# A change to a kernel

A Trainium2 kernel in raw Bass. Each change is traced through the code before it is run; then its result is given, and at the end why.

## The inputs

From the reference program:

~~~python
kernel_name = 'mk_decoder_postln_d1_seqx_r4_e9d6dc'
~~~

The reference program's inputs, by name, type and shape:

~~~text
x: float32 [8, 112, 256]
ctx_1024: float32 [8, 375, 256]
L0_attn_qkv_w: float32 [768, 256]
L0_attn_qkv_b: float32 [768]
L0_attn_proj_w: float32 [256, 256]
L0_attn_proj_b: float32 [256]
L0_xattn_ln_gamma: float32 [256]
L0_xattn_ln_beta: float32 [256]
L0_xattn_w_q: float32 [256, 1024]
L0_xattn_w_kv: float32 [256, 2048]
L0_xattn_w_out: float32 [1024, 256]
L0_xattn_b_out: float32 [256]
L0_xattn_gate: float32 [1]
L0_ffn_gate_w: float32 [256, 8]
L0_ffn_ew1: float32 [8, 256, 512]
L0_ffn_ew2: float32 [8, 256, 512]
L0_ffn_ew3: float32 [8, 512, 256]
L0_ffn_sw1: float32 [256, 512]
L0_ffn_sw2: float32 [256, 512]
L0_ffn_sw3: float32 [512, 256]
~~~

## The kernel

This version passes the check below. Parts that the changes do not touch are left out, as marked.

~~~python
from contextlib import ExitStack
import numpy as np
import concourse.bass as bass
from concourse import mybir
F32 = mybir.dt.float32
F32R = mybir.dt.float32r
U32 = mybir.dt.uint32
I32 = mybir.dt.int32
F16 = mybir.dt.float16
BF16 = mybir.dt.bfloat16
ALU = mybir.AluOpType
ACT = mybir.ActivationFunctionType
X = mybir.AxisListType.X
B, N, D = 8, 112, 256
P = 128
KD = D // P
H, HD = 16, 16
CH, CHD = 16, 64
INNER = CH * CHD
SK, ST = 375, 3
SKT = SK // ST
SKP = SK + 1
PAIRS = CH // 2
EXP = 8
HID = 2 * D
MH = HID // P
TOK = B * N
HALF = TOK // 2
VS = HD + 2
VW = VS + HD
EPS = 1e-5
SELF_SCALE = float(HD) ** -0.5
CROSS_SCALE = float(CHD) ** -0.5
WK = KD * HID
WE = 2 * 3 * WK
TILES = (2 * TOK + EXP * (P - 1)) // P
OVER = TILES - EXP
MORE = TOK // P - 1
SLOTS = TILES * P
XW = D + 2
TB = 6
X_SCALE = 2.0 ** 10
CHUNKS = 3 * (EXP + 1)
LATE = CHUNKS - 3 * (B - 1)
P_SCALE = 2.0 ** 14
FILLS = ["QA", "QB", "KA", "KB", "S0", "S1", "S2", "S3", "T0", "T1", "O0", "T2", "T3", "O1",
         "OT", "PJ", "NT", "R0", "R1", "Q0", "Q1"]
LAST_READ = {
    "QA": ("qk_stacked_t", 4, 0), "QB": ("qk_stacked_t", 4, 1), "KA": ("qk_stacked_t", 4, 2),
    "KB": ("qk_stacked_t", 4, 3),
    "S0": ("e_ready", 4, 0), "S1": ("e_ready", 4, 1), "S2": ("e_ready", 4, 2), "S3": ("e_ready", 4, 3),
    "T0": ("pt_lo", 4, 0), "T1": ("pt_lo", 4, 1), "T2": ("pt_lo", 4, 2), "T3": ("pt_lo", 4, 3),
    "O0": ("o_summed", 2, 0), "O1": ("o_summed", 2, 1), "OT": ("ot_lo", 1, 0),
    "PJ": ("res1", 1, 0),
    "NT": ("xnt_hi_ready", 2, 1), "R0": ("q_rows", 2, 0), "R1": ("q_rows", 2, 1), "Q0": ("qt_lo", 2, 0), "Q1": ("qt_lo", 2, 1),
}
# ... lines 57 to 65 stand in the diff
    return len(FILLS) * b + FILLS.index(name) + 1
def v_no(name, b):
    return len(V_FILLS) * b + V_FILLS.index(name) + 1
def v_before_output(b):
    return v_no("V02", b + 1) if not isinstance(b, int) or b + 1 < B else v_no("V12", b)
class Signals:
    def __init__(self, nc, ctx, block):
        self.nc, self.ctx, self.block, self.sems = nc, ctx, block, {}
    def __getitem__(self, name):
        if name not in self.sems:
            self.sems[name] = self.nc.alloc_semaphore(name=self.block + "_" + name)
        return self.sems[name]
    def clear(self):
        handles = list(self.sems.values())
        self.nc.clear_and_free_semaphores(handles)
        self.held = [self.nc.alloc_semaphore(name=f"{self.block}_held{i}", num=h.num) for i, h in enumerate(handles)]
    def release(self):
        for h in self.held:
            self.nc.release_semaphore(h)
def later(count):
    return not isinstance(count, int) or count > 0
def product(eng, out, lhs, rhs, start=True, stop=True, **kw):
    (lh, ll), (rh, rl) = lhs, rhs
    eng.matmul(out, ll, rh, start=start, stop=False, **kw)
    eng.matmul(out, lh, rl, start=False, stop=False, **kw)
    return eng.matmul(out, lh, rh, start=False, stop=stop, **kw)
def split_pair(nc, ctx, name, shape):
    return tuple(ctx.enter_context(nc.sbuf_tensor(f"{name}_{part}", shape, F32R)) for part in ("hi", "lo"))
def half_pair(nc, ctx, name, shape):
    return tuple(ctx.enter_context(nc.sbuf_tensor(f"{name}_{part}", shape, F16)) for part in ("hi", "lo"))
def product_over_width(pe, out, lhs, w, cols):
    for k in range(KD):
        last = product(pe, out, tuple(t[:, k, :] for t in lhs), tuple(t[:, k, cols] for t in w),
                       start=k == 0, stop=k == KD - 1)
    return last
def preparation_block(nc, sg, A, ident, consts, weights, qk_rot, v_all, v_cols):
    w_k, w_v, w_q, w_o, w_proj = weights
    with ExitStack() as ctx:
        def sb(name, shape, dt=F32):
            return ctx.enter_context(nc.sbuf_tensor(name, shape, dt))
        w_qkv = split_pair(nc, ctx, "w_qkv", [P, KD, 3 * D])
        raw = sb("raw", [P, 8, D])
        rope_sb = sb("rope_sb", [N, 2, HD])
        bias_qkv = sb("bias_qkv", [N, 3 * D])
        x_in = sb("x_in", [N, B, D])
        xt = [split_pair(nc, ctx, f"xt{i}", [P, KD, N]) for i in range(2)]
        qk = sb("qk", [N, 2, 2 * D])
        sin_part = sb("sin_part", [N, 2, 2 * D])
        ps_w = ctx.enter_context(nc.psum_tensor("ps_w", [P, 2, 512], F32))
        ps_x = ctx.enter_context(nc.psum_tensor("ps_x", [P, 2, 512], F32))
        ps_qk = ctx.enter_context(nc.psum_tensor("ps_qk", [P, 2, 512], F32))
        ps_v = ctx.enter_context(nc.psum_tensor("ps_v", [P, 2, 512], F32))
        plain = [(w_o, A["w_out"]), (w_k, A["w_kv"][:, 0:INNER]), (w_v, A["w_kv"][:, INNER:2 * INNER]), (w_q, A["w_q"])]
        plain_raw = [sb(f"plain_raw{i}", [P, 2048]) for i in range(4)]
        ctx_all = sb("ctx_all", [SKT, B * ST, D])
        ctx_sum = sb("ctx_sum", [SKT, B])
        v_abs = sb("v_abs", [N, 4, D])
        v_sum = sb("v_sum", [N, 2])
        heads, hw = 2 * H, HD // 2
        def plain_parts(i, half):
            (hi_w, lo_w), _ = plain[i]
            cols = slice(1024 * half, 1024 * half + 1024)
            return (lo_w[:, :, :].rearrange("p k n -> p (k n)")[:, cols], plain_raw[i][:, cols],
                    hi_w[:, :, :].rearrange("p k n -> p (k n)")[:, cols].bitcast(F32))
        block = ctx.enter_context(nc.Block())
        @block.sync
        def _(sp):
            sp.dma_start(raw[:, 0:6, :], A["qkv_w"].rearrange("(o p) d -> p o d", p=P)).then_inc(sg["raw0"], 16)
            def load_x(i, entries):
                sp.dma_start(x_in[:, entries, :], A["x"][entries].rearrange("b n d -> n b d")).then_inc(sg[f"x_loaded{i}"], 16)
            def load_plain(i):
                src = plain[i][1].rearrange("(k p) n -> p k n", p=P)
                sp.dma_start(plain_raw[i][:, :].rearrange("p (k n) -> p k n", k=src.shape[1]), src)\
                    .then_inc(sg[f"plain{i}"], 16)
            load_x(0, slice(0, 2))
            load_plain(2)
            load_x(1, slice(2, B))
            for i in (0, 1, 3):
                load_plain(i)
# ... lines 145 to 341 left out
def attention_block(nc, sg, A, x2_all, ident, consts, weights, qk_rot, v_all, raw, ffn_sg, w_max, gw_raw, xs, v_cols):
# ... lines 343 to 345 left out
    with ExitStack() as ctx:
# ... lines 347 to 398 left out
        def bank(name):
            if name[0] == "C":
                return ps_a[:, FILLS.index({"C0": "PJ", "C1": "NT"}[name]) % 2, :]
# ... lines 402 to 420 left out
        def _(sp):
            def entry(b):
# ... lines 423 to 440 left out
                if later(b):
                    sp.wait_ge(sg["a_full"], fill_no("OT", b - 1))
# ... lines 443 to 465 left out
        def _(pool):
# ... lines 467 to 506 left out
            def iteration(b, more):
                for s in range(PAIRS):
                    if more and s == 0:
                        for i, r in ((0, 0), (0, 1), (1, 0)):
                            stack_lo(b + 1, i, r)
                    if more and s == 6:
                        rsqrt(rstd[:, 1:2], mv[:, 1, :], "n2", b + 2)
                    normalise(b, s)
                    if more and s == 5:
                        rsqrt(rstd[:, 0:1], mv[:, 0, :], "n1", b + 2)
                    if more and s == 1:
                        residual(b + 1)
                    if more and s == 6:
# ... lines 520 to 525 left out
        def _(act):
            def hi(dst, src):
                return act.activation(dst, src, ACT.Copy)
            def v_hi(b):
                if later(b):
                    act.wait_ge(sg["a_full"], fill_no("O1", b - 1))
# ... lines 532 to 555 left out
            def self_pt(b, i):
# ... lines 557 to 559 left out
                elif later(b):
                    act.wait_ge(sg["a_full"], fill_no("O1", b - 1))
# ... lines 562 to 564 left out
            def ot_hi(b):
                if not later(b):
                    act.wait_ge(sg["o_scaling"], 1)
                act.wait_ge(sg["a_full"], fill_no("OT", b))
                act.activation(ot[0][:, :, :].rearrange("p k n -> p (k n)"), bank("OT")[:, 0:KD * N], ACT.Copy,
# ... lines 570 to 596 left out
            def k_hi(b, p):
                act.wait_ge(sg["k_full"], PAIRS * b + p + 1)
                if later(PAIRS * b + p - 1):
                    act.wait_ge(sg["s_full"], PAIRS * b + p - 1)
                hi(kt[0][:, p % 2, :], ps_k).then_inc(sg["kt_hi"], 1)
            def v_hi_cross(b, f):
                q, t = int(f[1]), int(f[2])
                act.wait_ge(sg["v_full"], v_no(f, b))
                if later(PAIRS * (b - 1) + 4 * q + 4):
                    act.wait_ge(sg["pv_full"], PAIRS * (b - 1) + 4 * q + 4)
                else:
                    act.wait_ge(sg["v_scaling"], 9)
                act.activation(v[0][:, q, t, :], ps_v[0:SKT, :], ACT.Copy, scale=v_scale[0:SKT, 0:1]).then_inc(sg["v_hi"], 1)
            def exps(b, s):
                act.wait_ge(sg["c_neg_ready"], PAIRS * b + s + 1)
                if later(PAIRS * b + s - 1):
                    act.wait_ge(sg["t_full"], PAIRS * b + s - 1)
                for h in range(2):
                    act.activation(probs[:, s % 2, h, :], ps_s[0:N, h, 0:SK], ACT.Exp, bias=c_neg[:, s % 2, h:h + 1],
                                   accum_out=c_sum[:, s % 2, h:h + 1]).then_inc(sg["c_exp"], 1)
            def cpt_hi(b, s):
                act.wait_ge(sg["t_full"], PAIRS * b + s + 1)
                if later(PAIRS * b + s):
                    act.wait_ge(sg["pv_full"], PAIRS * b + s)
                act.activation(cpt[0][:, :, :, :].rearrange("p h t n -> p h (t n)"), ps_t[0:SKT, :, 0:ST * N], ACT.Copy,
                               scale=P_SCALE).then_inc(sg["cpt_hi"], 1)
            def o_hi(b, s):
                act.wait_ge(sg["pv_full"], PAIRS * b + s + 1)
                if later(b):
                    act.wait_ge(sg["wo_full"], b)
                hi(oct_[0][:, s, :], ps_pv).then_inc(sg["oct_hi"], 1)
            def fill_hi(b, f):
                if f in ("QA", "QB", "KA", "KB"):
                    stacked_t(b, f)
                elif f[0] == "S":
                    self_exp(b, int(f[1]))
                elif f[0] == "T":
                    self_pt(b, int(f[1]))
                elif f[0] == "C":
                    ctx_hi(b, int(f[1]))
                elif f == "OT":
                    ot_hi(b)
                elif f == "NT":
                    xn_affine(b)
                elif f[0] == "R":
                    q_copy(b, int(f[1]))
                elif f[0] == "Q":
                    q_hi(b, int(f[1]))
            stack_hi(0)
            for f in ("QA", "QB", "KA", "KB"):
                fill_hi(0, f)
            v_hi(0)
            for f in ("S0", "S1", "S2", "S3"):
                fill_hi(0, f)
            fill_hi(0, "T0")
            fill_hi(0, "T1")
            act.wait_ge(sg["zeroed"], 6)
            fill_hi(0, "C0")
            fill_hi(0, "C1")
            fill_hi(0, "T2")
            fill_hi(0, "T3")
            k_hi(0, 0)
            v_hi_cross(0, "V00")
            v_hi_cross(0, "V01")
            fill_hi(0, "OT")
            k_hi(0, 1)
            v_hi_cross(0, "V02")
            fill_hi(0, "NT")
            xn_hi(0)
            v_hi_cross(0, "V10")
            fill_hi(0, "R0")
            fill_hi(0, "R1")
            fill_hi(0, "Q0")
            fill_hi(0, "Q1")
            def iteration(b, more):
                for s in range(PAIRS):
                    def place(n):
                        if more:
                            for f in FILL_AT.get((s, n), ()):
# ... lines 676 to 699 stand in the diff
                        v_hi(b + 1)
                    if s not in (1, 6):
                        place(3)
                    if s == 6:
                        pass
                    elif s >= 2:
                        o_hi(b, s - 2)
                    elif later(b):
                        o_hi(b - 1, s + 6)
                    if s == 1:
                        place(3)
                    if s >= 1:
                        cpt_hi(b, s - 1)
                    elif later(b):
                        cpt_hi(b - 1, 7)
                    place(4)
            iterations(act, iteration)
            o_hi(B - 1, 6)
            cpt_hi(B - 1, 7)
            o_hi(B - 1, 7)
        @block.vector
        def _(dve):
            def lo(dst, src, part):
                return dve.tensor_tensor(dst, src, part.bitcast(F32), ALU.subtract)
            def moments(src, st, mean_var, tag, count):
                dve.bn_stats(st, src).then_inc(sg[tag + "_stats"], 1)
                dve.wait_ge(sg[tag + "_stats"], count)
                dve.nop(nofuse=True)
                dve.bn_aggr(mean_var, st).then_inc(sg[tag + "_aggr"], 1)
                dve.wait_ge(sg[tag + "_aggr"], count)
                dve.tensor_scalar(mean_var[:, 1:2], mean_var[:, 1:2], EPS, None, ALU.add).then_inc(sg[tag + "_var"], 1)
            def norm(src, dst, mean_var, rs, tag, count):
                dve.wait_ge(sg[tag + "_rstd"], count)
                return dve.tensor_scalar(dst, src, mean_var[:, 0:1], rs, ALU.subtract, ALU.mult)
            def stack_lo(b):
                dve.wait_ge(sg["qk_hi"], 4 * b + 4)
                lo(stack[:, 1, :, 1, 2:4, :].bitcast(F32R), qk_src(b, 1, 1),
                   stack[:, 1, :, 1, 0:1, :].bitcast(F32R).to_broadcast([N, B, 2, HD])).then_inc(sg["k_lo"], 1)
            def v_split(b):
                dve.wait_ge(sg["v_self_hi"], b + 1)
                dve.scalar_tensor_tensor(v_self[:, :, :, VS:VW], v_heads(b), v_scale[0:N, 1:2], v_self[:, :, :, 0:HD],
                                         op0=ALU.mult, op1=ALU.subtract).then_inc(sg["v_self_lo"], 1)
            def self_max(b, f):
                src = bank(f"S{f}")[0:N, 0:4 * N].rearrange("p (a n) -> p a n", a=4)
                dve.wait_ge(sg["a_full"], fill_no(f"S{f}", b))
                dve.tensor_reduce(s_neg[:, f, :], src, X, ALU.max, negate=True).then_inc(sg["s_neg_ready"], 1)
            def self_pt(b, i):
                dve.wait_ge(sg["pt_hi"], 4 * b + i + 1)
                dst = slice(4 * (i % 2), 4 * (i % 2) + 4)
                dve.scalar_tensor_tensor(pt[1][:, dst, :].rearrange("p a n -> p (a n)"), bank(f"T{i}")[0:N, 0:4 * N], P_SCALE,
                                         pt[0][:, dst, :].rearrange("p a n -> p (a n)"), op0=ALU.mult, op1=ALU.subtract)\
                    .then_inc(sg["pt_lo"], 1)
            def o_norm(b, i):
                dve.wait_ge(sg["a_full"], fill_no(f"O{i}", b))
                src = bank(f"O{i}")[0:N, 0:8 * VW].rearrange("p (r b w) -> p r b w", r=2, w=VW)
                if later(2 * b + i):
                    dve.wait_ge(sg["o_normed"], 2 * b + i)
                dve.reciprocal(s_rcp[:, :, :], src[:, :, :, HD]).then_inc(sg["s_rcp_ready"], 1)
                dve.tensor_copy(o_sum[:, :, :, :], src[:, :, :, VS:VW]).then_inc(sg["o_part"], 1)
                dve.wait_ge(sg["o_part"], 2 * b + i + 1)
                dve.tensor_tensor(o_sum[:, :, :, :], o_sum[:, :, :, :], src[:, :, :, 0:HD], ALU.add).then_inc(sg["o_summed"], 1)
                dve.wait_ge(sg["o_summed"], 2 * b + i + 1)
                dve.wait_ge(sg["s_rcp_ready"], 2 * b + i + 1)
                if later(16 * b):
                    dve.wait_ge(sg["o_stored"], 16 * b)
                out = o_self[:, :, :].rearrange("p (r b) w -> p r b w", r=2)[:, :, 4 * i:4 * i + 4, :]
                dve.tensor_tensor(out, o_sum[:, :, :, :], s_rcp[:, :, :].unsqueeze(3).to_broadcast([N, 2, 4, HD]),
                                  ALU.mult).then_inc(sg["o_normed"], 1)
            def ot_lo(b):
                if not later(b):
                    dve.wait_ge(sg["o_scaling"], 1)
                dve.wait_ge(sg["ot_hi"], b + 1)
                dve.scalar_tensor_tensor(ot[1][:, :, :].rearrange("p k n -> p (k n)"), bank("OT")[:, 0:KD * N], o_scale[:, 0:1],
                                         ot[0][:, :, :].rearrange("p k n -> p (k n)").bitcast(F32), op0=ALU.mult, op1=ALU.subtract)\
                    .then_inc(sg["ot_lo"], 1)
            def ctx_lo(b, k):
                dve.wait_ge(sg["ctxt_hi"], 2 * b + k + 1)
                lo(ctxt[1][:, k, 0:SK], ctx_bank(b, k)[:, 0:SK], ctxt[0][:, k, 0:SK]).then_inc(sg["ctxt_lo"], 1)
            def residual_moments(b):
                dve.wait_ge(sg["a_full"], fill_no("PJ", b))
                dve.wait_ge(sg["x_res_ready"], b + 1)
                dve.tensor_tensor(res[:, :], bank("PJ")[0:N, 0:D], x_res[:, :], ALU.add).then_inc(sg["res1"], 1)
# ... lines 782 to 805 left out
            def v_lo_cross(b, f):
                q, t = int(f[1]), int(f[2])
                dve.wait_ge(sg["v_hi"], v_no(f, b))
                dve.scalar_tensor_tensor(v[1][:, q, t, :], ps_v[0:SKT, :], v_scale[0:SKT, 0:1], v[0][:, q, t, :],
                                         op0=ALU.mult, op1=ALU.subtract).then_inc(sg["v_lo"], 1)
# ... lines 811 to 832 left out
            def fill_lo(b, f):
                if f[0] == "S":
                    self_max(b, int(f[1]))
                elif f[0] == "T":
                    self_pt(b, int(f[1]))
                elif f[0] == "O" and f != "OT":
                    o_norm(b, int(f[1]))
                elif f[0] == "C":
                    ctx_lo(b, int(f[1]))
                elif f == "OT":
                    ot_lo(b)
                elif f == "PJ":
                    residual_moments(b)
                elif f == "NT":
                    xnt_split(b)
                elif f in ("Q0", "Q1"):
                    q_lo(b, int(f[1]))
            def chunk_max(q):
                dve.wait_ge(sg["chunk_loaded"], 16 * q + 16)
                dve.tensor_reduce(w_max[:, bass.ds(q, 1)], chunk[:, :], X, ALU.max, apply_absolute_value=True)\
                    .then_inc(sg["chunk_max"], 1)
            dve.wait_ge(sg["v_scale_full"], 1)
            dve.reduce_max(v_row[:, :], ps_v[0:3, 0:P], X).then_inc(sg["v_scaling"], 1)
            dve.wait_ge(sg["v_scaling"], 1)
            dve.tensor_scalar(v_row[:, :], v_row[:, :], 2.0 ** -50, None, ALU.max).then_inc(sg["v_scaling"], 1)
            dve.wait_ge(sg["v_scaling"], 2)
            dve.wait_ge(sg["masked"], 1)
            dve.tensor_tensor(v_row[:, :].bitcast(I32), v_row[:, :].bitcast(I32), v_mask[0:3, 0:1].bitcast(I32), ALU.bitwise_and)\
                .then_inc(sg["v_scaling"], 1)
            stack_lo(0)
            dve.wait_ge(sg["v_scale_full"], 2)
            dve.tensor_copy(v_pow[:, :], ps_v[:, P:P + 3]).then_inc(sg["v_scaling"], 1)
            dve.wait_ge(sg["v_scaling"], 4)
            dve.tensor_tensor(v_pow[:, 1:2], v_pow[:, 0:1], v_pow[:, 1:2], ALU.mult).then_inc(sg["v_scaling"], 1)
            dve.tensor_scalar(o_scale[:, :], v_pow[:, 2:3], 2.0 ** -13, None, ALU.mult).then_inc(sg["o_scaling"], 1)
            dve.wait_ge(sg["v_scaling"], 5)
            dve.tensor_tensor(v_scale[:, :].bitcast(I32), v_pow[:, 1:3].bitcast(I32), v_mask[:, :].bitcast(I32), ALU.bitwise_xor)\
                .then_inc(sg["v_scaling"], 1)
            dve.tensor_scalar(gate_v[:, :], gate[:, 0:1], 2.0 ** -27, None, ALU.mult).then_inc(sg["v_scaling"], 1)
            dve.wait_ge(sg["v_scaling"], 7)
            dve.tensor_scalar(v_scale[:, :], v_scale[:, :], 2.0 ** 12, None, ALU.mult).then_inc(sg["v_scaling"], 1)
            dve.tensor_tensor(gate_v[:, :], gate_v[:, :], v_pow[0:N, 1:2], ALU.mult).then_inc(sg["v_scaling"], 1)
            for f in ("S0", "S1", "S2", "S3"):
                fill_lo(0, f)
            v_split(0)
            fill_lo(0, "T0")
            fill_lo(0, "T1")
            dve.wait_ge(sg["zeroed"], 6)
            fill_lo(0, "C0")
            fill_lo(0, "C1")
            fill_lo(0, "O0")
            fill_lo(0, "T2")
            fill_lo(0, "T3")
            k_lo(0, 0)
            fill_lo(0, "O1")
            v_lo_cross(0, "V00")
            v_lo_cross(0, "V01")
            fill_lo(0, "OT")
            fill_lo(0, "PJ")
            x1_moments(0)
            xn_norm(0)
            k_lo(0, 1)
            v_lo_cross(0, "V02")
            fill_lo(0, "NT")
            v_lo_cross(0, "V10")
            fill_lo(0, "Q0")
            fill_lo(0, "Q1")
            def iteration(b, more):
                for s in range(PAIRS):
                    def place(n):
                        if more:
                            for f in FILL_AT.get((s, n), ()):
                                fill_lo(b + 1, f)
                    lo_first = s in (5, 6) or (s == 1 and later(b)) or (not more and s >= 5)
                    if lo_first:
                        late_cpt_lo(b, s)
                    if more and s == 6:
                        x1_moments(b + 1)
                    maxima(b, s)
                    if more and s == 6:
                        xn_norm(b + 1)
                    if s == 2:
# ... lines 915 to 940 stand in the diff
                        v_split(b + 1)
                    if s == 1 and later(b):
                        o_lo(b - 1, s + 6)
                    if s != 6:
                        place(3)
                    if s >= 2 and s != 6:
                        o_lo(b, s - 2)
                    elif s == 0 and later(b):
                        o_lo(b - 1, s + 6)
                    if more and s == 3:
                        chunk_max(3 * b + 1)
                    place(4)
                    if s == 2 and later(b):
                        x2_norm(b - 1)
                    if more and s == 7:
                        chunk_max(3 * b + 2)
                    if not more and s >= PAIRS - LATE:
                        chunk_max(3 * b + s - PAIRS + LATE)
            iterations(dve, iteration)
            cpt_lo(B - 1, 6)
            o_lo(B - 1, 6)
            cpt_lo(B - 1, 7)
            o_lo(B - 1, 7)
            x2_moments(B - 1)
            x2_norm(B - 1)
            dve.wait_ge(sg["x2_ready"], B)
        @block.tensor
        def _(pe):
            def free(name, b):
                i = FILLS.index(name)
                if name in ("PJ", "NT"):
                    pe.wait_ge(sg["ctxt_lo"], 2 * b + 1 + (name == "NT"))
                if i >= 2:
                    signal, per, which = LAST_READ[FILLS[i - 2]]
                    pe.wait_ge(sg[signal], per * b + which + 1)
                else:
                    last = [f for j, f in enumerate(FILLS) if j % 2 == i][-1]
                    signal, per, which = LAST_READ[last]
                    if later(b):
                        pe.wait_ge(sg[signal], per * (b - 1) + which + 1)
            def stacked_transpose(b, f):
                i, half = ("Q", "K").index(f[0]), ("A", "B").index(f[1])
                pe.wait_ge(sg["qk_lo"], 3 * b + 2 + i)
                if i:
                    pe.wait_ge(sg["k_lo"], b + 1)
                free(f, b)
                for j in range(4):
                    c = i * 1024 + (4 * half + j) * P
                    last = pe.transpose(bank(f)[:, j * N:(j + 1) * N], work[0:N, c:c + P], ident[0:N, 0:N])
                last.then_inc(sg["a_full"], 1)
            def self_scores(b, f):
                pe.wait_ge(sg["qk_stacked_t"], 4 * b + 4)
                free(f"S{f}", b)
                r = slice(64 * (f % 2), 64 * (f % 2) + 64)
                for j in range(4):
                    pr = 4 * (f // 2) + j
                    last = pe.matmul(bank(f"S{f}")[0:N, j * N:(j + 1) * N], qk_t[0][r, pr, :], qk_t[1][r, pr, :],
                                     start=True, stop=True)
                last.then_inc(sg["a_full"], 1)
            def self_pt(b, i):
                pe.wait_ge(sg["e_ready"], 4 * b + i + 1)
                free(f"T{i}", b)
                for j in range(4):
                    last = pe.transpose(bank(f"T{i}")[0:N, j * N:(j + 1) * N], e_self[:, 4 * i + j, :], ident[0:N, 0:N])
                last.then_inc(sg["a_full"], 1)
            def self_out(b, i):
                pe.wait_ge(sg["pt_lo"], 4 * b + 2 * i + 2)
                pe.wait_ge(sg["v_self_lo"], b + 1)
                if i == 0 and not later(b):
                    pe.wait_ge(sg["zeroed"], 4)
                free(f"O{i}", b)
                for j in range(8):
                    bb, r = 4 * i + j % 4, j // 4
                    out = bank(f"O{i}")[0:N, j * VW:(j + 1) * VW]
                    pe.matmul(out, pt[0][:, j, :], v_self[:, bb, r, :], start=True, stop=False)
                    last = pe.matmul(out[:, 0:VS], pt[1][:, j, :], v_self[:, bb, r, 0:VS], start=False, stop=True)
                last.then_inc(sg["a_full"], 1)
            def o_transpose(b):
                pe.wait_ge(sg["o_rows_loaded"], 16 * (b + 1))
                free("OT", b)
                for k in range(KD):
                    last = pe.transpose(bank("OT")[:, k * N:(k + 1) * N], o_rows[:, k * P:(k + 1) * P], ident[0:N, 0:N])
                last.then_inc(sg["a_full"], 1)
            def ctx_transpose(b, k):
                pe.wait_ge(sg["ctx_loaded"], 16 * (b + 1))
                if later(b):
                    if k == 0:
                        pe.wait_ge(sg["o_summed"], 2 * b + 2)
                    else:
                        pe.wait_ge(sg["ot_lo"], b + 1)
                for t in range(ST):
                    last = pe.transpose(ctx_bank(b, k)[:, t * SKT:(t + 1) * SKT], ctx_raw[:, t, k * P:(k + 1) * P],
                                        ident[0:SKT, 0:SKT])
                last.then_inc(sg["c_full"], 1)
            def out_project(b):
                pe.wait_ge(sg["ot_lo"], b + 1)
                free("PJ", b)
                product_over_width(pe, bank("PJ")[0:N, 0:D], ot, w_proj, slice(0, D)).then_inc(sg["a_full"], 1)
            def xn_transpose(b):
                pe.wait_ge(sg["xn_ready"], b + 1)
                free("NT", b)
                for k in range(KD):
                    last = pe.transpose(bank("NT")[:, k * N:(k + 1) * N], xn[:, k * P:(k + 1) * P], ident[0:N, 0:N])
                last.then_inc(sg["a_full"], 1)
            def q_project(b, i):
                pe.wait_ge(sg["xnt_lo_ready"], b + 1)
                free(f"R{i}", b)
                product_over_width(pe, bank(f"R{i}")[0:N, :], xnt, w_q, slice(512 * i, 512 * i + 512)).then_inc(sg["a_full"], 1)
            def q_transpose(b, i):
                pe.wait_ge(sg["q_rows"], 2 * b + i + 1)
                free(f"Q{i}", b)
                for j in range(4):
                    last = pe.transpose(bank(f"Q{i}")[:, j * N:(j + 1) * N], q_rows[:, i, j * P:(j + 1) * P], ident[0:N, 0:N])
                last.then_inc(sg["a_full"], 1)
            def k_project(b, p):
                pe.wait_ge(sg["ctxt_lo"], 2 * b + 2)
                if later(PAIRS * b + p):
                    pe.wait_ge(sg["kt_lo"], PAIRS * b + p)
                if later(PAIRS * b + p - 4):
                    pe.wait_ge(sg["oct_lo"], PAIRS * b + p - 4)
                m = slice(p * P, (p + 1) * P)
                for k in range(KD):
                    last = product(pe, ps_k, tuple(t[:, k, m] for t in w_k), tuple(t[:, k, :] for t in ctxt),
                                   start=k == 0, stop=k == KD - 1)
                last.then_inc(sg["k_full"], 1)
            def v_project(b, f):
                q, t = int(f[1]), int(f[2])
                if f == "V10" and later(b):
                    pe.wait_ge(sg["res2"], b)
                if later(v_no(f, b) - 1):
                    pe.wait_ge(sg["v_lo"], v_no(f, b) - 1)
                rows = slice(t * SKT, (t + 1) * SKT)
                for k in range(KD):
                    last = product(pe, ps_v[0:SKT, :], tuple(c[:, k, rows] for c in ctxt),
                                   tuple(w[:, k, 512 * q:512 * q + 512] for w in w_v), start=k == 0, stop=k == KD - 1)
                last.then_inc(sg["v_full"], 1)
            def scores(b, s):
                pe.wait_ge(sg["qt_lo"], 2 * b + 2)
                pe.wait_ge(sg["kt_lo"], PAIRS * b + s + 1)
                if later(2 * (PAIRS * b + s)):
                    pe.wait_ge(sg["c_exp"], 2 * (PAIRS * b + s))
                for h in range(2):
                    r = slice(64 * h, 64 * h + 64)
                    last = product(pe, ps_s[0:N, h, 0:SKP], tuple(t[r, s, :] for t in qt),
                                   tuple(t[r, s % 2, :] for t in kt))
                last.then_inc(sg["s_full"], 1)
            def p_transpose(b, s):
                pe.wait_ge(sg["p_normed"], PAIRS * b + s + 1)
                if later(PAIRS * b + s):
                    pe.wait_ge(sg["cpt_lo"], PAIRS * b + s)
                for h in range(2):
                    for t in range(ST):
                        last = pe.transpose(ps_t[0:SKT, h, t * N:(t + 1) * N],
                                            probs[:, s % 2, h, t * SKT:(t + 1) * SKT], ident[0:N, 0:N])
                last.then_inc(sg["t_full"], 1)
            def pv(b, s, k_done):
                pe.wait_ge(sg["cpt_lo"], PAIRS * b + s + 1)
                pe.wait_ge(sg["v_lo"], v_no("V02" if s < 4 else "V12", b))
                pe.wait_ge(sg["kt_lo"], k_done)
                if later(PAIRS * b + s):
                    pe.wait_ge(sg["oct_lo"], PAIRS * b + s)
                for t in range(ST):
                    for n, (a, w) in enumerate(((1, 0), (0, 1), (0, 0))):
                        for h in range(2):
                            at = (s % 4) * P + h * CHD
                            last = pe.matmul(ps_pv[h * CHD:(h + 1) * CHD, :], v[a][:, s // 4, t, at:at + CHD], cpt[w][:, h, t, :],
                                             start=t == 0 and n == 0, stop=t == ST - 1 and n == 2)
                last.then_inc(sg["pv_full"], 1)
            def cross_out(b, pairs=range(PAIRS)):
                if 0 in pairs:
                    pe.wait_ge(sg["v_lo"], v_before_output(b))
                pe.wait_ge(sg["oct_lo"], PAIRS * b + pairs[-1] + 1)
                for k in pairs:
                    last = product(pe, ps_v[0:N, 0:D], tuple(t[:, k, :] for t in oct_), tuple(t[:, k, :] for t in w_o),
                                   start=k == 0, stop=k == PAIRS - 1)
                if PAIRS - 1 in pairs:
                    last.then_inc(sg["wo_full"], 1)
            def fill(b, f):
                if f in ("QA", "QB", "KA", "KB"):
                    stacked_transpose(b, f)
                elif f[0] == "S":
                    self_scores(b, int(f[1]))
                elif f[0] == "T":
                    self_pt(b, int(f[1]))
                elif f == "OT":
                    o_transpose(b)
                elif f[0] == "O":
                    self_out(b, int(f[1]))
                elif f in ("C0", "C1"):
                    ctx_transpose(b, int(f[1]))
                elif f == "PJ":
                    out_project(b)
                elif f == "NT":
                    xn_transpose(b)
                elif f[0] == "R":
                    q_project(b, int(f[1]))
                else:
                    q_transpose(b, int(f[1]))
            pe.transpose(ps_v[0:3, 0:P], v_cols[:, :], ident[:, :]).then_inc(sg["v_scale_full"], 1)
            fill(0, "QA")
            fill(0, "QB")
            pe.wait_ge(sg["v_scaling"], 3)
            pe.transpose(ps_v[:, P:P + 3], v_row[:, :].to_broadcast([3, P]), ident[0:3, 0:3]).then_inc(sg["v_scale_full"], 1)
            for f in FILLS[2:FILLS.index("T1") + 1] + ["C0", "C1", "O0", "T2"]:
                fill(0, f)
            pe.wait_ge(sg["v_scaling"], 4)
            k_project(0, 0)
            fill(0, "T3")
            fill(0, "O1")
            v_project(0, "V00")
            v_project(0, "V01")
            fill(0, "OT")
            fill(0, "PJ")
            k_project(0, 1)
            v_project(0, "V02")
            fill(0, "NT")
            v_project(0, "V10")
            for f in ("R0", "R1", "Q0", "Q1"):
                fill(0, f)
            def iteration(b, more):
                for s in range(PAIRS):
                    def place(n):
                        if more:
                            for f in FILL_AT.get((s, n), ()):
                                fill(b + 1, f)
# ... lines 1166 to 1179 stand in the diff
                        p_transpose(b, s - 1)
                    elif later(b):
                        p_transpose(b - 1, 7)
                    if s == 2 and v_here(b, s, more):
                        v_project(b, V_AT[s])
                    place(3)
                    if s >= 2:
                        pv(b, s - 2, k_done)
                    elif s < 2 and later(b):
                        pv(b - 1, s + 6, k_done)
                    place(4)
            iterations(pe, iteration)
            p_transpose(B - 1, 7)
            pv(B - 1, 6, PAIRS * B)
            cross_out(B - 1, range(0, 6))
            pv(B - 1, 7, PAIRS * B)
            cross_out(B - 1, range(6, PAIRS))
def ffn_block(nc, sg, A, x2_all, ident, store, w_max, gw_raw, xs, out):
    with ExitStack() as ctx:
        def sb(name, shape, dt=F32):
            return ctx.enter_context(nc.sbuf_tensor(name, shape, dt))
        def pair(name, shape):
            return tuple(sb(f"{name}_{part}", shape, F16) for part in ("hi", "lo"))
        acc = nc.dram_tensor("moe_sum", (TOK + P, D), F32).ap()
        w_sh = pair("w_sh", [P, 3 * WK])
        w_ex = sb("w_ex", [P, EXP * WE], F16)
        spare = sb("spare", [P, 2, 3 * WK])
        raw = [store[:, :, :].rearrange("p b c -> p (b c)")[:, 0:3 * WK], spare[:, 0, :], spare[:, 1, :]]
        rows = w_ex[0:N, (EXP - 2) * WE:].bitcast(F32)[:, 0:2 * B * XW].rearrange("p (c b d) -> p c b d", c=2, b=B)
        y_out = store[0:N, :, :].rearrange("p b c -> p (b c)")[:, 0:B * D].rearrange("p (b d) -> p b d", b=B)
        m_cols = sb("m_cols", [P, 4])
        m_row = sb("m_row", [4, 1])
        inf_row = sb("inf_row", [4, 1])
        inf_col = sb("inf_col", [P, 4])
        p_cols = sb("p_cols", [P, 4])
        s_cols = sb("s_cols", [P, 4])
        unscale = sb("unscale", [P, 4])
        c_gate = sb("c_gate", [P, 1])
        c_y = sb("c_y", [P, 1])
        x2t = pair("x2t", [P, KD, TOK])
        gw = pair("gw", [P, KD, EXP])
        logits = sb("logits", [N, B, EXP])
        top = sb("top", [N, B, 8])
        top_i = sb("top_i", [N, B, 8], U32)
        top_f = sb("top_f", [N, B, 2])
        gap = sb("gap", [N, B])
        gap_e = sb("gap_e", [N, B])
        w_top = sb("w_top", [N, 2, B])
        eid = sb("eid", [N, EXP])
        pick = sb("pick", [N, 2, B * EXP])
        chosen = sb("chosen", [N, B, EXP], BF16)
        below = sb("below", [N, N])
        below16 = sb("below16", [N, N], BF16)
        ones16 = sb("ones16", [N, N], BF16)
        steps = sb("steps", [N, EXP, MORE])
        earlier = sb("earlier", [N, EXP, EXP])
        first = sb("first", [N, EXP])
        tile_no = sb("tile_no", [1, OVER, EXP])
        spill = sb("spill", [N, EXP, MORE])
        tiles = sb("tiles", [N, EXP])
        mix = sb("mix", [N, EXP, EXP])
        base = sb("base", [N, EXP])
        home = sb("home", [N, EXP])
        shift_e = sb("shift_e", [N, EXP])
        tiles_end = sb("tiles_end", [1, EXP])
        slot_e = sb("slot_e", [N, B * EXP])
        slot_pick = sb("slot_pick", [N, 2, B * EXP])
        slot_f = sb("slot_f", [N, 2 * B])
        slot = sb("slot", [N, 2 * B], U32)
        over_e = sb("over_e", [1, OVER, EXP])
        over_n = sb("over_n", [1, OVER])
        over_at = sb("over_at", [1, OVER], I32)
        s_act = sb("s_act", [P, 2, 512])
        g = sb("g", [P, 2, 512])
        gsh = pair("gsh", [P, MH, TOK])
        xs_in = sb("xs_in", [P, TB, XW])
        xst = pair("xst", [P, 2, KD * P])
        late = gsh[0][:, :, :].rearrange("p m n -> p (m n)")
        gt = [late[:, i * 2 * MH * P:(i + 1) * 2 * MH * P].rearrange("p (j c) -> p j c", j=2) for i in range(2)]
        y_sb = late[:, 4 * MH * P:].bitcast(F32).rearrange("p (j d) -> p j d", j=3)
# ... lines 1260 to 1821 left out
~~~

## The check

Each version is built for the chip and then run in the instruction-level simulator with its race detector on. The run must end, and the outputs must be finite and agree with the reference within bounds. A version can fail by a data race, a semaphore race, a deadlock, NaN or inf, wrong values, a read of memory that it has not written, or a refusal by the build. The simulator fills memory that was never written with NaN and refuses most reads of bytes that still belong to an earlier tile. The race detector takes semaphore waits and drains, with what follows from them, as order. Queue order serves between TensorE's matmuls and transposes, except in the row-tile case below; on another engine it does not order a compute instruction's write after an earlier compute instruction's read, whatever the distance. It also counts as data races, when nothing orders them, two engines on one PSUM bank and 32-partition quadrant, reads included; two matmuls from different row tiles of one tiling mode into one bank and quadrant; and two Pool instructions in which different Q7 cores both read or both write the same 16 partitions, the cores being counted from each operand's start partition. A wait on an engine's compute instruction covers its earlier compute instructions. Most reads of SBUF or PSUM bytes last written under another tensor's name are refused, padding included.

## Change 1, to the kernel above

~~~diff
--- before.py
+++ after.py
@@ -57,9 +57,10 @@
 V_FILLS = ["V00", "V01", "V02", "V10", "V11", "V12"]
 FILL_AT = {(0, 2): ["QA"], (0, 3): ["QB"], (0, 4): ["KA"], (1, 0): ["KB"], (1, 3): ["S0", "S1"],
            (2, 1): ["S2", "S3"], (2, 3): ["T0"], (2, 4): ["T1"], (3, 1): ["O0", "T2"],
-           (3, 2): ["T3"], (3, 4): ["O1"], (5, 1): ["OT", "C0"], (5, 3): ["C1", "PJ"],
+           (3, 2): ["T3"], (4, 0): ["O1"], (5, 1): ["OT", "C0"], (5, 3): ["C1", "PJ"],
            (6, 3): ["NT"], (7, 1): ["R0", "R1"], (7, 2): ["Q0", "Q1"]}
 V_AT = {0: "V02", 2: "V10", 3: "V11", 4: "V12", 6: "V00", 7: "V01"}
+V_FIRST = (3, 6)
 def v_here(b, s, more):
     return s in V_AT and (s < 6 or more) and (later(b) or s not in (0, 2))
 def fill_no(name, b):
@@ -676,24 +677,26 @@
                                 fill_hi(b + 1, f)
                     if more and s == 0:
                         stack_hi(b + 1)
-                    if s == 2:
+                    if s == 2 or s in V_FIRST:
                         exps(b, s)
                     place(0)
+                    if s in V_FIRST and v_here(b, s, more):
+                        v_hi_cross(b if s < 6 else b + 1, V_AT[s])
                     if s + 2 < PAIRS:
                         k_hi(b, s + 2)
                     elif more:
                         k_hi(b + 1, s + 2 - PAIRS)
-                    if s in (3, 7):
+                    if s == 7:
                         exps(b, s)
                     place(1)
-                    if s not in (2, 3, 7):
+                    if s not in (2, 7) and s not in V_FIRST:
                         exps(b, s)
                     if s == 6:
                         place(3)
                         o_hi(b, s - 2)
                         if more:
                             xn_hi(b + 1)
-                    if v_here(b, s, more):
+                    if s not in V_FIRST and v_here(b, s, more):
                         v_hi_cross(b if s < 6 else b + 1, V_AT[s])
                     place(2)
                     if more and s == 0:
@@ -915,26 +918,25 @@
                         place(0)
                     if not lo_first and (s >= 2 or later(b)):
                         late_cpt_lo(b, s)
-                    if s == 2:
-                        place(1)
-                    else:
+                    if s != 2:
                         place(0)
+                    if s in V_FIRST and v_here(b, s, more):
+                        v_lo_cross(b if s < 6 else b + 1, V_AT[s])
                     if s + 2 < PAIRS:
                         k_lo(b, s + 2)
                     elif more:
                         k_lo(b + 1, s + 2 - PAIRS)
                     if more and s == 0:
                         stack_lo(b + 1)
-                    if s != 2:
-                        place(1)
                     if s == 2 and later(b):
                         x2_moments(b - 1)
+                    place(1)
                     if more and s == 2:
                         chunk_max(3 * b)
                     if s == 6:
                         o_lo(b, s - 2)
                         place(3)
-                    if v_here(b, s, more):
+                    if s not in V_FIRST and v_here(b, s, more):
                         v_lo_cross(b if s < 6 else b + 1, V_AT[s])
                     place(2)
                     if more and s == 0:
@@ -1166,14 +1168,16 @@
                     k_done = PAIRS * b + min(s + 3, PAIRS if not more else s + 3)
                     scores(b, s)
                     place(0)
+                    if s in V_FIRST and v_here(b, s, more):
+                        v_project(b if s < 6 else b + 1, V_AT[s])
                     if s + 2 < PAIRS:
                         k_project(b, s + 2)
                     elif more:
                         k_project(b + 1, s + 2 - PAIRS)
-                    place(1)
                     if s == 2 and later(b):
                         cross_out(b - 1)
-                    if s != 2 and v_here(b, s, more):
+                    place(1)
+                    if s != 2 and s not in V_FIRST and v_here(b, s, more):
                         v_project(b if s < 6 else b + 1, V_AT[s])
                     place(2)
                     if s >= 1:
~~~

### Trace

1. The hunks, in the diff's order.
   - Constants: `O1` moves from place (3, 4) to (4, 0) on every engine that walks `FILL_AT`. `V_FIRST = (3, 6)` is new. `V_AT` is unchanged, so these trips carry V11 of entry b and V00 of entry b+1.
   - ACT: at s = 3 and s = 6 `exps` moves ahead of `place(0)`, and `v_hi_cross` moves ahead of `k_hi`. Touches `ps_v`, `v[0]`, `probs`, `ps_s`, `c_exp`, `v_hi`.
   - DVE: `v_lo_cross` moves ahead of `k_lo` at s = 3 and 6. At s = 2 `place(1)` moves after `k_lo` and `x2_moments`. Touches `v[1]`, `ps_v`, the S banks, `v_lo`, `s_neg_ready`.
   - PE: `v_project` moves ahead of `k_project` at s = 3 and 6. `cross_out(b - 1)` moves ahead of `place(1)` at s = 2. Touches `ps_v`, `ps_k`, `ctxt`, `v_full`, `k_full`.

2. `O1` at (4, 0). FILLS order runs T3, O1, OT; places now run (3,2), (4,0), (5,1), so `a_full` numbers keep their order. PE `free("O1")` waits on `LAST_READ["T2"]`, `pt_lo` 4b'+3, and `self_out` waits `pt_lo` 4b'+4, both met by DVE at s = 3. DVE reads it in `o_norm` at s = 4, after `maxima(b, 4)`, which needs only scores(4), issued before O1 on PE. C0 at (5,1) waits `o_summed` 2b'+2, still earlier on DVE. No cycle appears here.

3. The s = 2 reorder. PE now issues `k_project(b, 4)`, `cross_out(b - 1)`, then S2 and S3. DVE issues `k_lo(b, 4)`, `x2_moments(b - 1)`, then the maxima of S2 and S3. Could `cross_out` wait on something behind it? It waits `v_lo >= v_no("V02", b)`, done at s = 0, and `oct_lo >= 8b`, which is `o_lo(b - 1, 7)` on DVE at s = 1. Both precede. ACT's exponentials of S2, S3 come after `k_hi(b, 4)`, which needs only `k_full` and `s_full` 8b+3. The engines agree on order. V10 still waits `res2` at s = 2, and still follows `cross_out` on PE.

4. s = 3 with V11. PE: `pe.wait_ge(sg["v_lo"], v_no(f, b) - 1)` is 6b+4, the split of V10 at s = 2, so `ps_v` is free. ACT `v_hi_cross` waits `pv_full >= 8(b-1)+8 = 8b`, pv(b-1, 7), issued at s = 1. ACT's earlier `exps(b, 3)` waits `t_full` 8b+2, issued on PE at s = 2 by `p_transpose(b, 1)`. `k_hi(b, 5)` follows `v_hi_cross` on ACT as `k_project` follows `v_project` on PE. The operands `ctxt` belong to entry b, whose `k_project(b, 0)` waited `ctxt_lo >= 2b+2` long before. This trip closes.

5. s = 6 with V00 of b+1: `ps_v` and `v`. PE waits `v_lo` 6b+6 (V12, s = 4). ACT waits `pv_full >= 8b+4`, pv(b, 3) at s = 5. These hold, and no queue waits on something behind it: ACT runs `exps(b, 6)` then V00, DVE runs `maxima(b, 6)`, V00, `k_lo(b+1, 0)`.

6. s = 6 with V00 of b+1: the operands. `v_project` reads `tuple(c[:, k, rows] for c in ctxt)` for k = 0 and 1, yet its own waits are `v_lo` and, for V10 only, `res2`. Who orders the read after the writes of `ctxt` for b+1? In the old order `k_project(b + 1, 0)` stood in front with `pe.wait_ge(sg["ctxt_lo"], 2 * b + 2)`, here 2(b+1)+2. That wait now comes after V00.

7. Is another wait on PE sufficient? C0 is at (5,1) and C1 at (5,3). For b = 0, `ctxt_lo` must reach 4 for entry 1: value 3 is C0, value 4 is C1.
   - `free("PJ", 1)` at (5,3) waits `ctxt_lo >= 2*1 + 1 = 3`. It covers slab k = 0 only.
   - `free("NT", 1)` waits 4, but NT is at (6,3), behind V00.
   - pv(0, 3) at the end of s = 5 waits `cpt_lo` 4, `kt_lo` with k_done = min(8, 8 or more) = 8, `v_lo` 3 and `oct_lo` 3. On DVE, `k_lo(0, 7)` is issued at s = 5 before `place(1)`, hence before C1 at `place(3)`. `o_lo(0, 2)`, which makes `oct_lo` 3, ran at s = 4. `cpt_lo` 4 is pair 3; the tail after the loop leaves pairs 6 and 7, so the late split at trip s is of pair s-2 and pair 3 is split at s = 5 under `lo_first`, at the head of the trip.
   - scores(0, 6) waits `qt_lo` 2, `kt_lo` 7 and `c_exp` 12. `c_exp` 12 is ACT's `exps(0, 5)`, issued before ACT's `place(3)` with C1.
   - `place(0)` at s = 6 has no entry. V00 itself waits `v_lo` 6, from V12 at s = 4.

8. Could a later DVE instruction cover C1? `o_lo(0, 3)` follows `place(3)` on DVE at s = 5 and makes `oct_lo` 4. The PE waits for `oct_lo` 4 are in `k_project(1, 0)` and pv(0, 4), both after V00. The same holds for `cpt_lo` 5 (pair 4, split at s = 6). So nothing orders V00 after ACT's hi write (`ctxt_hi`) or DVE's `ctxt[1][:, 1, 0:SK]` write of C1.

9. PE queue order places V00 after C1's transposes, but the data travels on through ACT and DVE before landing in `ctxt`. The Trainium skill's overview says engines run in parallel and meet only through semaphores, so issue order on PE says nothing about those writes. V00 reads rows 0 to 124 of slab 1 in both halves while they may be being written: a read against writes on two engines in SBUF, on every trip that has a following entry. The prologue is clean, since there `k_project(0, 0)` precedes `v_project(0, "V00")`.

10. Weighing. No operand shape changes, and no deadlock shows in steps 2 to 5. Stale context values are a possible outcome of the same fault, but they depend on timing, whereas the missing order holds on every schedule. The forecast is that the race detector reports slab 1 of `ctxt`, PE read against ACT or DVE write, at s = 6.

Verdict before the run: it fails with a data race (chance of passing: 4 in 100).

### Result

The version failed with a data race.

~~~text
RaceCondition: Single-core race (core 0)
READ(ctxt_lo) without proper synchronization with prior op WRITE(ctxt_lo) which is DVE instruction #147, but this READ is only synchronized with DVE instructions through #146.
Prior Instruction I-1796 : DVE TensorTensor wait:S[attn_ctxt_hi]>=4 out=[dt.float32r@ctxt_lo_set+376:[[752, 128], [1, 375]]] in=[dt.float32@ps_a_set:[[1024, 128], [1, 375]], dt.float32@ctxt_hi_set+376:[[752, 128], [1, 375]]] op=AluOpType.subtract  update:S[attn_ctxt_lo]++1
Current Instruction I-2886 :  PE Matmult out=[dt.float32@ps_vx_set:[[512, 125], [1, 512]]] in=[dt.float32r@w_v_hi_set+1024:[[2048, 128], [1, 512]], dt.float32r@ctxt_lo_set+376:[[752, 128], [1, 125]]] start_tensor_calc=False stop_tensor_calc=False tile_size=(128, 128) tile_position=(0, 0) 
Prior Instruction Traceback:
  File
~~~

## Trying a fix

Steps 6 to 8 found this fault. I-1796 is `ctx_lo(1, 1)`, waiting `attn_ctxt_hi` 4 and writing `ctxt_lo_set+376`. I-2886 is V00's first k = 1 product, with `w_v_hi_set+1024`. A repair can supply `ctxt_lo` 2b+2 before V00; its own `v_project` keeps the early position.

~~~diff
--- before.py
+++ after.py
@@ -1068,4 +1068,6 @@
             def v_project(b, f):
                 q, t = int(f[1]), int(f[2])
+                if f == "V00":
+                    pe.wait_ge(sg["ctxt_lo"], 2 * b + 2)
                 if f == "V10" and later(b):
                     pe.wait_ge(sg["res2"], b)
~~~

For b+1 the wait asks for 2(b+1)+2, the increment of C1's `ctxt_lo`; that split waits `ctxt_hi`, so both halves are ordered. ACT and DVE place C1 at s = 5, ahead of V00 at s = 6, and PE has issued its transposes, so no cycle shows. The prologue's wait for 2 was already met by `k_project(0, 0)`. The remaining risk is a second fault in the moved lines or left-out waits; the printed ones hold, so passing is likely. Chance of passing: 90 in 100.

The patched version passed the check.

The patched version passed, which confirms that the wait orders V00 after C1's splits and brings no deadlock; it was not run on a chip. The patch cures the fault. V00 keeps its place ahead of `k_project(b + 1, 0)` and gives up only a start before C1's low half lands. In the prologue the wait adds nothing, as the forecast says. No other printed place needs the same mend: V01, V02 and V10 to V12 follow a `k_project` of their entry.

## Why change 1 failed

A read of what another engine wrote must be ordered after the last write that it reads, by a wait that covers that write, its own or an earlier one on its queue, or by what else follows from waits and drains, and a call's place in its own queue does not stand in for that order. Before the change, V00 was protected by the wait that `k_project` had already made on the same queue. The rule comes from the message and the code, and the overview page of the Trainium skill agrees that engines meet only through semaphores. On a chip nothing orders the pair either, so V00 could read stale context; not run there.

The trace in hindsight. The forecast was right, for the real cause. Steps 6 to 8 decided it, and they hold: the overtaken wait, the value that covers one slab only, and the DVE instructions that precede C1. The message settles that no other wait covers the low half of slab 1, and it names the DVE half, where step 10 left ACT or DVE open. Step 7's split of pair 3 at the head of s = 5 rested on the left-out `late_cpt_lo`, inferred from the tail. The patched version keeps the order of steps 2 to 5, so their finding of no deadlock holds in the simulator.

To carry over. When a call on one engine's queue moves ahead of another that reads the same buffer, list the waits the overtaken call made and check that the moved call, or something before it, still waits for the last write that the moved call reads, which here is the second slab's and not only the first's.
